# A change to a kernel

A Trainium2 kernel in raw Bass for eight cores. Each change is traced through the code before it is run; then its result is given, and at the end why.

## The reference

~~~python
import numpy as np
import jax
import jax.numpy as jnp
def _softmax(x, axis=-1):
    return jax.nn.softmax(x, axis=axis)
def _gelu(x):
    return jax.nn.gelu(x, approximate=True)
def _silu(x):
    return jax.nn.silu(x)
def _sigmoid(x):
    return jax.nn.sigmoid(x)
def _layernorm(x, axis=-1, eps=1e-5):
    m = jnp.mean(x, axis=axis, keepdims=True)
    v = jnp.var(x, axis=axis, keepdims=True)
    return (x - m) / jnp.sqrt(v + eps)
def _scatter_add(tgt, idx, src, axis=0):
    return tgt.at[idx].add(src)
def _segment_sum(src, seg, n):
    return jax.ops.segment_sum(src, seg, n)
kernel_name = 'mk_adaln_d1_jaxref_1024_7e81a6'
def setup_inputs(seed: int = 0):
    np.random.seed(seed)
    _w = jnp.asarray
    def _L0_attn_setup():
        import jax, jax.numpy as jnp
        import numpy as np
        K_HEADS = 16
        key = jax.random.key(seed)
        k1, k2 = jax.random.split(key)
        z = jax.random.normal(k1, (2, 2048, 1024), dtype=jnp.float32)
        W_qkv = jax.random.normal(k2, (3072, 1024), dtype=jnp.float32) * (1.0 / np.sqrt(1024))
        return {'z': z, 'W_qkv': W_qkv}
    _L0_attn_in = _L0_attn_setup()
    def _L0_ffn_setup():
        import jax, jax.numpy as jnp
        import numpy as np
        HIDDEN = 1024
        INNER = 4096
        def _weight_quant(w):
            scale = 1.0 / jnp.clip(jnp.mean(jnp.abs(w)), 1e-05)
            wq = jnp.clip(jnp.round(w * scale), -1.0, 1.0) / scale
            return w + jax.lax.stop_gradient(wq - w)
        def _act_quant(x):
            scale = 127.0 / jnp.clip(jnp.max(jnp.abs(x), axis=-1, keepdims=True), 1e-05)
            xq = jnp.clip(jnp.round(x * scale), -128.0, 127.0) / scale
            return x + jax.lax.stop_gradient(xq - x)
        def _bitlinear(x, w):
            return jnp.einsum('bsi,oi->bso', _act_quant(x), _weight_quant(w))
        key = jax.random.key(seed)
        k0, k1, k2, k3 = jax.random.split(key, 4)
        x = jax.random.normal(k0, (4, 2048, HIDDEN), dtype=jnp.float32)
        w_gate = jax.random.normal(k1, (INNER, HIDDEN), dtype=jnp.float32) / np.sqrt(HIDDEN)
        w_up = jax.random.normal(k2, (INNER, HIDDEN), dtype=jnp.float32) / np.sqrt(HIDDEN)
        w_down = jax.random.normal(k3, (HIDDEN, INNER), dtype=jnp.float32) / np.sqrt(INNER)
        return {'x': x, 'w_gate': w_gate, 'w_up': w_up, 'w_down': w_down}
    _L0_ffn_in = _L0_ffn_setup()
    _L0_c = _w((lambda *s: np.random.randn(*s).astype(np.float32) * 0.05)(8, 1024))
    _L0_wmod = _w((lambda *s: np.random.randn(*s).astype(np.float32) * 0.05)(1024, 6 * 1024) * (1024 ** -0.5))
    _d = {
        "L0_attn_z": _L0_attn_in["z"],
        "L0_attn_W_qkv": _L0_attn_in["W_qkv"],
        "L0_ffn_w_gate": _L0_ffn_in["w_gate"],
        "L0_ffn_w_up": _L0_ffn_in["w_up"],
        "L0_ffn_w_down": _L0_ffn_in["w_down"],
        "L0_c": _L0_c,
        "L0_wmod": _L0_wmod,
    }
    _x0 = _d["L0_attn_z"]
    _d["L0_attn_z"] = jax.random.normal(jax.random.fold_in(jax.random.key(seed), 1), (8, 2048, 1024), dtype=_x0.dtype)
    del _x0
    return _d
def reference(L0_attn_z, L0_attn_W_qkv, L0_ffn_w_gate, L0_ffn_w_up, L0_ffn_w_down, L0_c, L0_wmod):
    def _L0_attn_ref(z, W_qkv):
        import jax, jax.numpy as jnp
        import numpy as np
        K_HEADS = 16
        b, n, D = z.shape
        k = K_HEADS
        Dh = D // k
        qkv = jnp.einsum('bnd,ed->bne', z, W_qkv)
        qkv = qkv.reshape(b, n, k, 3, Dh).transpose(3, 0, 2, 1, 4)
        q, kk, v = (qkv[0], qkv[1], qkv[2])
        scale = 1.0 / jnp.sqrt(jnp.asarray(Dh, dtype=z.dtype))
        scores = jnp.einsum('bhnd,bhmd->bhnm', q, kk) * scale
        A = jax.nn.softmax(scores, axis=-1)
        out = jnp.einsum('bhnm,bhmd->bhnd', A, v)
        return out.transpose(0, 2, 1, 3).reshape(b, n, D)
    def _L0_ffn_ref(x, w_gate, w_up, w_down):
        import jax, jax.numpy as jnp
        import numpy as np
        HIDDEN = 1024
        INNER = 4096
        def _weight_quant(w):
            scale = 1.0 / jnp.clip(jnp.mean(jnp.abs(w)), 1e-05)
            wq = jnp.clip(jnp.round(w * scale), -1.0, 1.0) / scale
            return w + jax.lax.stop_gradient(wq - w)
        def _act_quant(x):
            scale = 127.0 / jnp.clip(jnp.max(jnp.abs(x), axis=-1, keepdims=True), 1e-05)
            xq = jnp.clip(jnp.round(x * scale), -128.0, 127.0) / scale
            return x + jax.lax.stop_gradient(xq - x)
        def _bitlinear(x, w):
            return jnp.einsum('bsi,oi->bso', _act_quant(x), _weight_quant(w))
        gate = jax.nn.silu(_bitlinear(x, w_gate))
        up = _bitlinear(x, w_up)
        return _bitlinear(gate * up, w_down)
    x = L0_attn_z
    mod = (_silu(L0_c) @ L0_wmod).reshape(L0_c.shape[0], 6, 1, -1)
    sa, ca, ga, sb, cb, gb = (mod[:, 0], mod[:, 1], mod[:, 2], mod[:, 3], mod[:, 4], mod[:, 5])
    ga = (2 * (ga >= 0) - 1) * jnp.maximum(jnp.abs(ga), 0.25)
    gb = (2 * (gb >= 0) - 1) * jnp.maximum(jnp.abs(gb), 0.25)
    h = _layernorm(x, axis=-1) * (1 + ca) + sa
    x = x + ga * _L0_attn_ref(h, L0_attn_W_qkv)
    h = _layernorm(x, axis=-1) * (1 + cb) + sb
    x = x + gb * _L0_ffn_ref(h, L0_ffn_w_gate, L0_ffn_w_up, L0_ffn_w_down)
    return x
~~~

## The kernel

This version passes the check below. Parts that the changes do not touch are left out, as marked.

~~~python
import numpy as np
import concourse.bass as bass
import concourse.mybir as mybir
from collections import deque
from concourse.bass_utils import run_bass_kernel_spmd
F32 = mybir.dt.float32
BF16 = mybir.dt.bfloat16
I32 = mybir.dt.int32
FP8 = mybir.dt.float8e4
AF = mybir.ActivationFunctionType
ALU = mybir.AluOpType
AX = mybir.AxisListType.X
D, T, NH, DH, NI = 1024, 2048, 16, 64, 4096
NP = NH // 2
NDB = D // 128
RND = 1.5 * 2.0 ** 23
EPS = 1e-5
ROOT = float(127 << 22)
TOP = 320.0
NPT = 8
class Lane:
    def __init__(self, nc, eng, name):
        self.e = eng
        self.sem = nc.alloc_semaphore("done_" + name)
        self.n = 0
        self.seen = {}
    def did(self, ins):
        ins.then_inc(self.sem, 1)
        self.n += 1
        return (self.sem, self.n)
    def need(self, *toks):
        for tok in toks:
            if tok is None:
                continue
            sem, val = tok
            if self.seen.get(id(sem), 0) < val:
                self.e.wait_ge(sem, val)
                self.seen[id(sem)] = val
class Flow:
    def __init__(self, nc, name):
        self.sem = nc.alloc_semaphore("dma_" + name)
        self.n = 0
    def go(self, lane, out, in_, **kw):
        lane.e.dma_start(out=out, in_=in_, **kw).then_inc(self.sem, 16)
        self.n += 16
        return (self.sem, self.n)
    def tok(self):
        return (self.sem, self.n) if self.n else None
def build_nc():
    nc = bass.Bass("TRN2", target_bir_lowering=False)
    PE, V = Lane(nc, nc.tensor, "pe"), Lane(nc, nc.vector, "dve")
    S, G = Lane(nc, nc.scalar, "act"), Lane(nc, nc.gpsimd, "pool")
    Y = Lane(nc, nc.sync, "sp")
    def din(name, shape, dt=F32):
        return nc.dram_tensor(name, shape, dt, kind="ExternalInput").ap()
    x_d = din("x", [T, D])
    xT_d = din("xT", [D, T])
    c_d = din("c", [1, D])
    wmod_d = din("wmodT", [6 * D, D])
    wqk_d = din("wqk", [NP * 128, 2048])
    wv_d = din("wv", [4 * 128, 2048])
    wg_d = din("wg", [128, 32768])
    wu_d = din("wu", [128, 32768])
    wd_d = din("wd", [128, 32768])
    identf_d = din("identf", [128, 128])
    onesf_d = din("onesf", [128, 128])
    onesb_d = din("onesb", [128, 128], BF16)
    bswap_d = din("bswap", [128, 128], BF16)
    cst_d = din("cst", [128, 4])
    x2_d = nc.dram_tensor("x2d", [4 * NP * 128, 512], F32, kind="Internal").ap()
    td_d = nc.dram_tensor("td", [128, 32768], FP8, kind="Internal").ap()
    out_d = nc.dram_tensor("outT", [D, T], F32, kind="ExternalOutput").ap()
    base = -(-nc.sbuf_base // 32) * 32
    KB = 1024
    def at(name, kb, shape, dt):
        return nc.alloc_sbuf_tensor_at(name, shape, dt, offset=base + int(kb * KB))[:]
    ident = at("ident", 0, [128, 128], F32)
    onesf = at("ones_f", 0.5, [128, 128], F32)
    onesb = at("ones_b", 1, [128, 128], BF16)
    bswap = at("b_swap", 1.25, [128, 128], BF16)
    cst = at("cst_s", 1.5, [128, 4], F32)
    modv = at("modv", 1.53125, [128, 48], F32)
    avec = at("avec", 1.71875, [128, 8], F32)
    bvec = at("bvec", 1.75, [128, 8], F32)
    gav = at("gav", 1.78125, [128, 8], F32)
    gbv = at("gbv", 1.8125, [128, 8], F32)
    gtmp = at("gtmp", 1.84375, [128, 16], F32)
    bns = at("bns", 1.90625, [128, 4 * 12], F32)
    bnm = at("bnm", 2.09375, [128, 8], F32)
    rstd = at("rstd", 2.125, [128, 8], F32)
    macc = at("macc", 206, [128, 96], F32)
    mstat = at("mstat", 2.34375, [128, 12], F32)
    nkm = at("nkm", 2.40625, [128, 16], F32)
    m1 = at("m1", 2.5625, [128, 16], F32)
    sc1 = at("sc1", 2.625, [128, 8], F32)
    sc2 = at("sc2", 2.65625, [128, 8], F32)
    o = 3
    tg = at("tg", o, [128, 32768], FP8)
    tu = at("tu", o + 32, [128, 32768], FP8)
    xin = [at("xin%d" % i, o + 4 * i, [128, 1024], F32) for i in range(8)]
    wm = [at("wm%d" % i, o + 32 + 4 * i, [128, 1024], F32) for i in range(6)]
    cB = at("cB", o + 56, [128, 1024], F32)
    mjunk = at("mjunk", o + 60, [128, 1024], F32)
    o = 67
    hA = at("hA", o, [128, NDB * T], BF16)
    o = 99
    Vt = [at("Vt%d" % i, o + 8 * i, [128, 32 * 128], BF16) for i in range(3)]
    Kz = [[at("Kz%d%d" % (i, h), o + 24 + 8 * i + 4 * h, [128, T], BF16) for h in range(2)]
          for i in range(2)]
    Qz = [[at("Qz%d%d" % (i, h), o + 40 + 2 * i + h, [128, 512], BF16) for h in range(2)]
          for i in range(3)]
    o = 145
    PT = [at("PT%d" % i, o + 2 * i, [128, 1024], BF16) for i in range(NPT)]
    o = 161
    wqk = [at("wqk%d" % i, o + 4 * i, [128, 2048], BF16) for i in range(2)]
    wv = at("wv", o + 8, [128, 2048], BF16)
    o = 173
    stg = [at("stg%d" % i, o + 4 * i, [128, 1024], F32) for i in range(4)]
    o = 189
    Rt = at("Rt", o, [128, 512], F32)
    Dt = at("Dt", o + 2, [128, 1024], F32)
    xr = [at("xr%d" % i, o + 6 + 2 * i, [128, 512], F32) for i in range(2)]
    sqn = [at("sqn%d" % i, o + 10 + i, [128, 512], BF16) for i in range(2)]
    yrt = at("yrt", o + 12, [128, 512], F32)
    tdo = [at("tdo%d" % i, o + 14 + i, [128, 1024], FP8) for i in range(2)]
    Dc = at("Dc", o + 16, [128, 32], F32)
    o = 67
    x2n = at("x2n", o, [128, 2048], F32)
    lb = [at("lb%d" % i, o + 8 + i, [128, 512], BF16) for i in range(2)]
    lq = [at("lq%d" % i, o + 10 + i, [128, 512], BF16) for i in range(2)]
    hq = [at("hq%d" % i, o + 12 + 4 * i, [128, 2048], BF16) for i in range(2)]
    lmu = at("lmu", o + 20, [128, 256], F32)
    lvr = at("lvr", o + 21, [128, 256], F32)
    lrs = at("lrs", o + 22, [128, 256], F32)
    alB = [at("alB%d" % i, o + 23 + i, [128, 256], F32) for i in range(2)]
    dg1 = at("dg1", o + 25, [128, 512], F32)
    lam = at("lam", o + 27, [128, 256], F32)
    s2B = at("s2B", o + 28, [128, 256], F32)
    gmB = [at("gmB%d" % i, o + 29 + i, [128, 256], F32) for i in range(2)]
    gup = [at("gup%d" % i, 99 + 32 * i, [128, 32 * 256], F32) for i in range(2)]
# ... lines 141 to 152 left out
    psS = nc.alloc_psum_tensor("psS", [128, 2048], F32)[:]
    psV = nc.alloc_psum_tensor("psV", [128, 1024], F32)[:]
    psA, psD = psV[:, 0:512], psV[:, 512:1024]
    psP = nc.alloc_psum_tensor("psP", [128, 1024], F32)[:]
    def bankS(i):
        return psS[:, i * 512:(i + 1) * 512]
    def bankP(i):
        return psP[:, i * 512:(i + 1) * 512]
# ... lines 161 to 163 left out
    for dst, src in [(cst, cst_d), (ident, identf_d), (onesf, onesf_d), (onesb, onesb_d),
                     (bswap, bswap_d)]:
        f_c.go(Y, dst, src)
    t_const = f_c.go(Y, cB, bass.AP(c_d.tensor, 0, [[0, 128], [1, D]]))
    for lane in (V, S, PE, G):
        lane.need(t_const)
# ... lines 170 to 172 left out
    wm_tok = {}
    modt = {}
    def mod_load(k):
        b = k % 6
        Y.need(wm_free[b])
        wm_tok[k] = f_wm[b].go(Y, wm[b], wmod_d[k * 128:(k + 1) * 128, :])
    mj = {"t": None}
    def mod_dot(k):
        b = k % 6
        V.need(wm_tok[k], t_silc, mj["t"])
        t = V.did(V.e.scalar_tensor_tensor(mjunk, wm[b], 1.0, cB, ALU.mult, ALU.mult,
                                           accum_out=modv[:, k:k + 1]))
        mj["t"] = wm_free[b] = modt[k] = t
    def gate_vec(dst, col):
        src = modv[:, col:col + 8]
        tq, uq = gtmp[:, 0:8], gtmp[:, 8:16]
        V.need(modt[col + 7], gate_vec_t[0])
        a = V.did(V.e.tensor_scalar(tq, src, 0.25, None, ALU.max))
        b = V.did(V.e.tensor_scalar(uq, src, -0.25, None, ALU.min))
# ... lines 192 to 203 left out
    def take_bank(b=None):
        if b is None:
            b = 1 if p_one[0] else p_next[0] % 2
            p_next[0] += 1
        PE.need(p_free[b])
        return b
    jobs = deque()
    job_state = {"cur": None, "due": 0.0}
    def job(n, needs, mm, after, cost):
        jobs.append((n, needs, mm, after))
        job_state["due"] += cost
    def run_jobs(budget):
        used = 0.0
        while used < budget:
            if job_state["cur"] is None:
                if not jobs:
                    return used
                n, needs, mm, after = jobs.popleft()
                needs()
                job_state["cur"] = [n, 0, mm, after, take_bank()]
            cur = job_state["cur"]
            ins, cost = cur[2](cur[1], bankP(cur[4]))
            cur[1] += 1
            used += cost
            job_state["due"] -= cost
            if cur[1] == cur[0]:
                tok = PE.did(ins)
                p_free[cur[4]] = cur[3](bankP(cur[4]), tok)
                job_state["cur"] = None
        return used
    f_wqk = [Flow(nc, "wqk%d" % i) for i in range(2)]
    f_wv = Flow(nc, "wv")
    wqk_tok, wv_tok = {}, {}
    wqk_free, wv_free = [None, None], [None]
    def load_wqk(c):
        G.need(wqk_free[c % 2])
        wqk_tok[c] = f_wqk[c % 2].go(G, wqk[c % 2], wqk_d[c * 128:(c + 1) * 128, :])
    def load_wv(p):
        G.need(wv_free[0])
        wv_tok[p] = f_wv.go(G, wv, wv_d[p * 128:(p + 1) * 128, :])
    exp_tok, s_tok, av_tok = {}, {}, {}
    k_tok, q_tok, v_tok = {}, {}, {}
    sq_free = [None, None]
    sq_n = [0]
    km_tok = {}
    def half(hd):
        return slice(64 * hd, 64 * hd + 64)
    def job_qk(c, w, n):
        wt = wqk[c % 2]
        if w:
            dst = [Kz[c % 2][h][half(h), n * 512:(n + 1) * 512] for h in range(2)]
            reader = s_tok.get((c - 2) * 64 + 63)
        else:
            dst = [Qz[(4 * c + n) % 3][h][half(h), :] for h in range(2)]
            reader = s_tok.get((4 * c + n - 3) * 16 + 15)
        sb = sq_n[0] % 2
        sq_n[0] += 1
        st = {}
        def needs():
            PE.need(wqk_tok[c])
        def mm(i, bank):
            return PE.e.matmul(bank, wt[:, (w * 8 + i) * 128:(w * 8 + i + 1) * 128],
                               hA[:, i * T + n * 512:i * T + (n + 1) * 512],
                               start=(i == 0), stop=(i == 7)), 1.0
        def after(bank, tok):
            wqk_free[c % 2] = tok
            V.need(tok, reader)
            V.did(V.e.tensor_copy(dst[0], bank[half(0), :]))
            t = V.did(V.e.tensor_copy(dst[1], bank[half(1), :]))
            if w:
                k_tok[(c, n)] = t
            else:
                st["q"] = t
            G.need(t, sq_free[sb])
            G.need(G.did(G.e.tensor_tensor(sqn[sb][half(0), :], dst[0], dst[0], ALU.mult)))
            st["sq"] = G.did(G.e.tensor_tensor(sqn[sb][half(1), :], dst[1], dst[1], ALU.mult))
            G.need(st["sq"])
            return t
        job(8, needs, mm, after, 8.0)
        def needs_n():
            PE.need(st["sq"])
        def mm_n(i, bank):
            return PE.e.matmul(bank, bswap, sqn[sb], start=True, stop=True), 1.0
        def after_n(bank, tok):
            sq_free[sb] = tok
            V.need(tok)
            if w:
                t = V.did(V.e.reduce_max(nkm[:, n:n + 1], bank, axis=AX))
                if n == 3:
                    V.need(t)
                    a = V.did(V.e.reduce_max(nkm[:, 4:5], nkm[:, 0:4], axis=AX))
                    V.need(a)
                    a = V.did(V.e.tensor_scalar(nkm[:, 5:6].bitcast(I32),
                                                nkm[:, 4:5].bitcast(I32), 0.5, ROOT,
                                                ALU.mult, ALU.add))
                    V.need(a)
                    km_tok[c] = V.did(V.e.tensor_scalar(nkm[:, 6 + c % 2:7 + c % 2], nkm[:, 5:6],
                                                        -1.0, None, ALU.mult))
                return t
            t = V.did(V.e.tensor_scalar(yrt.bitcast(I32), bank.bitcast(I32), 0.5, ROOT,
                                        ALU.mult, ALU.add))
            V.need(t, km_tok[c])
            col = nkm[:, 6 + c % 2:7 + c % 2]
            qz = Qz[(4 * c + n) % 3]
            V.did(V.e.tensor_scalar(qz[0][64:65, :], yrt[64:65, :], col[64:65, :], TOP,
                                    ALU.mult, ALU.add))
            q_tok[(c, n)] = V.did(V.e.tensor_scalar(qz[1][0:1, :], yrt[0:1, :], col[0:1, :], TOP,
                                                    ALU.mult, ALU.add))
            return t
        return lambda: job(1, needs_n, mm_n, after_n, 1.0)
    def job_v(p, u):
        def needs():
            PE.need(wv_tok[p])
        def mm(i, bank):
            k, db = i // 8, i % 8
            kt = 2 * u + k
            return PE.e.matmul(bank[:, k * 256:(k + 1) * 256],
                               hA[:, db * T + kt * 128:db * T + (kt + 1) * 128],
                               wv[:, db * 256:(db + 1) * 256],
                               start=(db == 0), stop=(db == 7)), 0.5
        def after(bank, tok):
            wv_free[0] = tok
            for j in range(2):
                c = 2 * p + j
                V.need(tok, av_tok.get((c - 3) * 64 + 63), ones_tok)
                dst = Vt[c % 3][:, u * 512:(u + 1) * 512].rearrange(
                    "p (k h e) -> p k h e", k=2, h=2)[:, :, :, 0:64]
                src = bank.rearrange("p (k j h e) -> p k j h e", k=2, j=2, h=2)[:, :, j, :, :]
                t = V.did(V.e.tensor_copy(dst, src))
                v_tok[(c, u)] = t
            return t
        job(16, needs, mm, after, 8.0)
    for i in range(3):
        G.did(G.e.memset(Vt[i], 1.0))
    for i in range(3):
        for h in range(2):
            G.did(G.e.memset(Qz[i][h], 0.0))
    for i in range(2):
        for h in range(2):
            ones_tok = G.did(G.e.memset(Kz[i][h], 0.0))
            G.need(ones_tok)
            row = 64 * (1 - h)
            ones_tok = G.did(G.e.memset(Kz[i][h][row:row + 1, :], 1.0))
            G.need(ones_tok)
    V.need(ones_tok)
    PE.need(ones_tok)
    load_wqk(0)
    load_wv(0)
    load_wqk(1)
    f_x = [Flow(nc, "x%d" % i) for i in range(8)]
    x_tok, x_free = {}, [None] * 8
    def x_load(t):
        Y.need(x_free[t % 8])
        x_tok[t] = f_x[t % 8].go(Y, xin[t % 8], x_d[t * 128:(t + 1) * 128, :])
    for k in range(6):
        mod_load(k)
    for t in range(4):
        x_load(t)
    for k in range(6, 16):
        mod_dot(k - 6)
        mod_load(k)
    for k in range(10, 16):
        mod_dot(k)
    V.need(modt[15])
    t_avec = V.did(V.e.tensor_scalar(avec, modv[:, 8:16], 1.0, None, ALU.add))
    for t in range(4, 8):
        x_load(t)
    bankS_free = [None] * 4
    bns_t = [None]
    for n in range(4):
        xt = []
        for i in range(4):
            t = n * 4 + i
            xs = xin[t % 8]
            V.need(x_tok[t], bns_t[0])
            V.e.bn_stats(bns[:, i * 12:i * 12 + 6], xs[:, 0:512])
            a = V.did(V.e.bn_stats(bns[:, i * 12 + 6:i * 12 + 12], xs[:, 512:1024]))
            V.need(a)
            xt.append(V.did(V.e.bn_aggr(bnm[:, 2 * i:2 * i + 2], bns[:, i * 12:i * 12 + 12])))
        bns_t[0] = xt[3]
        S.need(xt[3])
        var4 = bass.AP(bnm.tensor, 1, [[8, 128], [2, 4]])
        sd = S.did(S.e.activation(rstd[:, 0:4], var4, AF.Sqrt, bias=cst[:, 0:1]))
        V.need(sd)
        rs = V.did(V.e.reciprocal(rstd[:, 4:8], rstd[:, 0:4]))
        V.need(rs)
        for i in range(4):
            t = n * 4 + i
            xt[i] = V.did(V.e.tensor_scalar(xin[t % 8], xin[t % 8], bnm[:, 2 * i:2 * i + 1],
                                            rstd[:, 4 + i:5 + i], ALU.subtract, ALU.mult))
        PE.need(xt[3])
        last = [None, None]
        for db in range(8):
            b = db % 4
            PE.need(bankS_free[b])
            for i in range(4):
                t = n * 4 + i
                ins = PE.e.transpose(bankS(b)[:, i * 128:(i + 1) * 128],
                                     xin[t % 8][:, db * 128:(db + 1) * 128], ident)
            tp = PE.did(ins)
            dst = hA[:, db * T + n * 512:db * T + (n + 1) * 512]
            if db % 2:
                S.need(tp, t_avec)
                bankS_free[b] = last[0] = S.did(S.e.activation(
                    dst, bankS(b), AF.Identity, scale=avec[:, db:db + 1], bias=modv[:, db:db + 1]))
            else:
                V.need(tp, t_avec)
                bankS_free[b] = last[1] = V.did(V.e.tensor_scalar(
                    dst, bankS(b), avec[:, db:db + 1], modv[:, db:db + 1], ALU.mult, ALU.add))
        for i in range(4):
            x_free[(n * 4 + i) % 8] = tp
        if n < 2:
            for i in range(4):
                x_load(8 + n * 4 + i)
        if n == 0:
            for k in range(16, 22):
                mod_load(k)
        PE.need(last[0], last[1])
        norm_k = job_qk(0, 1, n)
        job_v(0, 2 * n)
        norm_k()
        job_v(0, 2 * n + 1)
        run_jobs(1e9)
    job_qk(0, 0, 0)()
    run_jobs(1e9)
    f_st = [Flow(nc, "stg%d" % i) for i in range(4)]
    st_free = [None] * 4
    st_n = [0]
    tern_tok = {}
    mean_tok = [None, None, None]
    p1_last = [None]
    f_td = [Flow(nc, "tdo%d" % i) for i in range(2)]
    bg = deque()
    def piece_mean(m, k):
        src = (wg_d, wu_d, wd_d)[m]
        st = {}
        def load():
            b = st["b"] = st_n[0] % 4
            st_n[0] += 1
            Y.need(st_free[b])
            st["t"] = f_st[b].go(Y, stg[b], src[:, k * 1024:(k + 1) * 1024])
        def red():
            b = st["b"]
            V.need(st["t"])
            st_free[b] = mean_tok[m] = V.did(V.e.reduce_sum(
                macc[:, m * 32 + k:m * 32 + k + 1], stg[b], axis=AX, apply_absolute_value=True))
        return load, [red]
    def piece_tern(m, k):
        src = (wg_d, wu_d, wd_d)[m]
        st = {}
        def load():
            b = st["b"] = st_n[0] % 4
            st_n[0] += 1
            Y.need(st_free[b])
            st["t"] = f_st[b].go(Y, stg[b], src[:, k * 1024:(k + 1) * 1024])
        def p1():
            b = st["b"]
            G.need(st["t"], scale_tok[m])
            t = G.did(G.e.tensor_scalar(stg[b], stg[b], mstat[:, 4 * m + 1:4 * m + 2], RND,
                                        ALU.mult, ALU.add))
            G.need(t)
            st["p1"] = G.did(G.e.tensor_scalar(stg[b], stg[b], RND + 1.0, RND - 1.0,
                                               ALU.min, ALU.max))
        def p2():
            b = st["b"]
            if m < 2:
                dst = (tg, tu)[m][:, k * 1024:(k + 1) * 1024]
            else:
                dst = tdo[k % 2]
                V.need(f_td[k % 2].tok())
            V.need(st["p1"])
            if m == 0:
                V.need(x_free[7])
            t = V.did(V.e.tensor_scalar(dst, stg[b], -RND, None, ALU.add, saturate=False))
            st_free[b] = tern_tok[(m, k)] = t
            if m == 2:
# ... lines 480 to 483 left out
    def job_scale(m):
        ms = mstat[:, 4 * m:4 * m + 4]
        def needs():
            V.need(mean_tok[m])
            t = V.did(V.e.reduce_sum(ms[:, 2:3], macc[:, m * 32:(m + 1) * 32], axis=AX))
            PE.need(t)
        def mm(i, bank):
            return PE.e.matmul(bank[:, 0:1], onesf, ms[:, 2:3], start=True, stop=True), 0.5
        def after(bank, tok):
            V.need(tok)
            t = V.did(V.e.tensor_scalar(ms[:, 0:1], bank[:, 0:1], 1.0 / (NI * D), 1e-5,
                                        ALU.mult, ALU.max))
            V.need(t)
            scale_tok[m] = V.did(V.e.reciprocal(ms[:, 1:2], ms[:, 0:1]))
            return t
        jobs.appendleft((1, needs, mm, after))
        job_state["due"] += 0.5
    def piece_mod(k):
        return (lambda: mod_load(k)), [lambda: mod_dot(k)]
    def vec_b():
        V.need(modt[39])
        vb_tok[0] = V.did(V.e.tensor_scalar(bvec, modv[:, 32:40], 1.0, None, ALU.add))
    vb_tok = [None]
    gv_tok = {}
    for m in range(2):
        for k in range(32):
            bg.append(piece_mean(m, k))
    bg.append((lambda: None, [lambda: job_scale(0)]))
    for k in range(24, 48):
        bg.append(piece_mod(k))
    bg.append((lambda: job_scale(1), [vec_b]))
    for m in range(2):
        for k in range(32):
            bg.append(piece_tern(m, k))
    for k in range(32):
        bg.append(piece_mean(2, k))
    bg.append((lambda: None, [lambda: job_scale(2)]))
    for k in range(32):
        bg.append(piece_tern(2, k))
    later = deque()
    def bg_tick(step, start=None):
        for _ in range(len(later)):
            when, part = later.popleft()
            if when <= step:
                part()
            else:
                later.append((when, part))
        if start and bg:
            load, parts = bg.popleft()
            load()
            for i, part in enumerate(parts):
                later.append((step + start + 3 * i, part))
    f_xr = [Flow(nc, "xr%d" % i) for i in range(2)]
    f_x2 = [Flow(nc, "x2s%d" % i) for i in range(2)]
# ... lines 538 to 542 left out
    def load_xr(g):
        c, q = g // 4, g % 4
        b = g % 2
        Y.need(f_x2[b].tok())
        xr_tok[g] = f_xr[b].go(Y, xr[b], xT_d[c * 128:(c + 1) * 128, q * 512:(q + 1) * 512])
    def emit_scores(s):
        g, kt = s // 16, s % 16
        c, q = g // 4, g % 4
        b = s % 2
        PE.need(s_free[b], k_tok[(c, kt // 4)], q_tok[(c, q)])
        for hd in range(2):
            ins = PE.e.matmul(bankS(2 * b + hd), Kz[c % 2][hd][:, kt * 128:(kt + 1) * 128],
                              Qz[g % 3][hd], start=True, stop=True)
        s_tok[s] = PE.did(ins)
    def emit_exp(s):
        b = s % 2
        S.need(s_tok[s], av_tok.get(s - NPT))
        exp_tok[s] = s_free[b] = S.did(S.e.activation(
            PT[s % NPT], psS[:, b * 1024:(b + 1) * 1024], AF.Exp, scale=0.125))
    def emit_av(s):
        g, kt = s // 16, s % 16
# ... lines 564 to 575 left out
    def finish_group(g):
# ... lines 577 to 586 left out
        V.need(t)
        V.did(V.e.tensor_tensor(Rt[lo, :], psA[lo, :], Dt[hi, 0:512], ALU.mult))
        t = V.did(V.e.tensor_tensor(Rt[hi, :], psD[lo, :], Dt[hi, 512:1024], ALU.mult))
        av_free[0] = den_free[0] = t
        V.need(t, xr_tok[g], gv_tok["a"])
        t = V.did(V.e.scalar_tensor_tensor(xr[b], Rt, gav[:, c:c + 1], xr[b], ALU.mult, ALU.add))
        Y.need(t)
        x2_tok[(c, q)] = f_x2[b].go(Y, x2_d[(q * NP + c) * 128:(q * NP + c + 1) * 128, :], xr[b])
# ... lines 595 to 601 left out
    def bc3(ap2, rep):
        return ap2.unsqueeze(1).broadcast_to([128, rep, ap2.shape[1]])
    def norm2_stages(g):
# ... lines 605 to 607 left out
        def load():
            for c in range(NP):
                Y.need(x2_tok[(c, q)])
            Y.need(ln["x2n_free"], wqk_free[0], wqk_free[1])
            src = bass.AP(x2_d.tensor, q * NP * 128 * 512 + off,
                          [[512, 128], [128 * 512, NP], [1, 256]])
            st["x"] = f_x2n.go(Y, x3, src)
        def cast(j):
            def f():
                b = j % 2
                S.need(st["x"], ln["lb"][b], ln["lq"][b])
                S.e.activation(lb[b], x2n[:, j * 512:(j + 1) * 512], AF.Copy)
                st["c%d" % j] = S.did(S.e.activation(lq[b], x2n[:, j * 512:(j + 1) * 512],
                                                     AF.Square))
            return f
# ... lines 623 to 637 left out
        def var():
            bank = bankP(st["b"])
            V.need(st["mm"])
            t = V.did(V.e.tensor_scalar(lmu, bank[:, 0:256], 1.0 / D, None, ALU.mult))
            V.need(t)
            t = V.did(V.e.tensor_mul(lrs, lmu, lmu))
            V.need(t)
            t = V.did(V.e.scalar_tensor_tensor(lvr, bank[:, 256:512], 1.0 / D, lrs,
                                               ALU.mult, ALU.subtract))
            p_free[st["b"]] = t
            S.need(t)
            st["sd"] = S.did(S.e.activation(lvr, lvr, AF.Sqrt, bias=cst[:, 0:1]))
        def apply1():
            V.need(st["sd"])
            t = V.did(V.e.reciprocal(lrs, lvr))
            V.need(t)
            a = V.did(V.e.tensor_mul(lmu, lmu, lrs))
            t = V.did(V.e.tensor_tensor(x3, x3, bc3(lrs, 8), ALU.mult))
            V.need(a, t)
            st["n"] = V.did(V.e.tensor_tensor(x3, x3, bc3(lmu, 8), ALU.subtract))
        def affine():
            S.need(st["n"], vb_tok[0])
            for c in range(8):
                sl = x2n[:, c * 256:(c + 1) * 256]
                t = S.did(S.e.activation(sl, sl, AF.Identity, scale=bvec[:, c:c + 1],
                                         bias=modv[:, 24 + c:25 + c]))
            st["h"] = t
        def absmax():
            V.need(st["h"], ln["lam"])
            st["am"] = V.did(V.e.tensor_reduce(lam, x2n.rearrange("p (c t) -> p t c", c=8),
                                               AX, ALU.max, apply_absolute_value=True))
        def maxT():
# ... lines 670 to 684 left out
            V.need(t)
            t = V.did(V.e.tensor_scalar(sc1[:, 0:2], sc1[:, 0:2], 127.0, None, ALU.mult))
            V.need(scale_tok[0])
            t = V.did(V.e.tensor_scalar(sc1[:, 2:4], mm1, mstat[:, 0:1], 1.0 / 127.0,
                                        ALU.mult, ALU.mult))
            V.need(t, ln["dg1"])
            for k in range(4):
                t = V.did(V.e.tensor_scalar(dg1[:, k * 128:(k + 1) * 128], ident,
                                            sc1[:, k:k + 1], None, ALU.mult))
            st["dg"] = t
        def spread():
# ... lines 696 to 703 left out
            V.need(st["h"])
            t = V.did(V.e.tensor_tensor(x3, x3, bc3(bankP(b)[:, 0:256], 8), ALU.mult))
            p_free[b] = t
            V.need(t, hq_free[g % 2])
            hq_tok[g] = ln["x2n_free"] = V.did(V.e.tensor_scalar(
                hq[g % 2], x2n, RND, RND, ALU.add, ALU.subtract))
        return [load, lambda: None, cast(0), cast(1),
                lambda: (stat(0)(), cast(2)()), lambda: (stat(1)(), cast(3)()),
# ... lines 712 to 715 left out
    for k in range(16, 24):
        mod_dot(k)
        if k < 18:
            mod_load(k + 6)
    gv_tok["a"] = gate_vec(gav, 16)
    def queue_group(c, q):
        todo = [(c, 0, q + 1)] if q < 3 else []
        if c + 1 < NP:
            todo += [(c + 1, 1, n) for n in ((0,), (1,), (2, 3), ())[q]]
            todo += [(c + 1, 0, 0)] if q == 3 else []
        more = [((c + 1) // 2, 2 * q + u) for u in range(2)] if c % 2 and c + 1 < NP else []
        norm = None
        for t in todo:
            nxt = job_qk(*t)
            if norm:
                norm()
# ... lines 732 to 739 left out
    LAST = 32 * 16
    av_due = deque(range(LAST))
    def due(s):
        return (s // 16) * 16 + 5.5 + 0.76 * (s % 16)
    side = deque()
    step = 0
    while av_due:
        s = step
        if s < LAST:
            g, kt = s // 16, s % 16
            c, q = g // 4, g % 4
            if kt == 0:
                run_jobs(1e9)
                queue_group(c, q)
                if q == 3 and c + 2 < NP:
# ... lines 755 to 761 left out
        if s < LAST:
            run_jobs(job_state["due"] / max(1, 15 - kt))
        if s >= 31 * 16:
            if not side and (0 not in hq_tok) and not gv["done"]:
# ... lines 766 to 768 left out
            if side:
                side.popleft()()
        bg_tick(s, 7 if (s % 16) in (0, 3, 5, 8, 11, 13) else None)
        step += 1
    while side:
        side.popleft()()
    for _ in range(30):
        bg_tick(step)
        step += 1
    run_jobs(1e9)
    gv_tok["b"] = gate_vec(gbv, 40)
    f_dt = [Flow(nc, "dt%d" % i) for i in range(3)]
# ... lines 781 to 794 left out
    def run_side(n):
        for _ in range(n):
            if side:
                side.popleft()()
    def emit_A(g, hook):
# ... lines 800 to 803 left out
        def second(i):
# ... lines 805 to 810 left out
            t = V.did(V.e.tensor_tensor(gb[:, i * 512:(i + 1) * 512], sg[b], bankS(2 + b),
                                        ALU.mult))
            sg_free[b] = u_free[b] = t
            gup_tok[(g, i)] = t
            if i % 4 == 3:
                V.need(t, ff["mab_free"], f_x2[0].tok(), f_x2[1].tok())
                v = gb[:, (i - 3) * 512:(i + 1) * 512].rearrange("p (o t) -> p t o", o=8)
                mab_tok[g] = V.did(V.e.tensor_reduce(
# ... lines 819 to 821 left out
        for i in range(16):
# ... lines 823 to 826 left out
            for o_ in range(2):
                for db in range(8):
                    w = ((2 * i + o_) * 8 + db) * 128
                    ins = PE.e.matmul(bankS(b)[:, o_ * 256:(o_ + 1) * 256], tg[:, w:w + 128],
                                      hq[g % 2][:, db * 256:(db + 1) * 256],
                                      start=(db == 0), stop=(db == 7))
            tG = PE.did(ins)
            PE.need(u_free[b])
            for o_ in range(2):
                for db in range(8):
                    w = ((2 * i + o_) * 8 + db) * 128
                    ins = PE.e.matmul(bankS(2 + b)[:, o_ * 256:(o_ + 1) * 256], tu[:, w:w + 128],
                                      hq[g % 2][:, db * 256:(db + 1) * 256],
                                      start=(db == 0), stop=(db == 7))
            tU = PE.did(ins)
            hq_free[g % 2] = tU
            V.need(tG, al_tok[g], sg_free[b])
            ty = V.did(V.e.tensor_tensor(
                sg[b].rearrange("p (o t) -> p o t", o=2),
                bankS(b).rearrange("p (o t) -> p o t", o=2), bc3(alB[g % 2], 2), ALU.mult))
            g_free[b] = al_free[g % 2] = ty
            S.need(ty)
# ... lines 849 to 853 left out
    def quant_stages(g):
        gb, gqb = gup[g % 2], gq[g % 2]
        st = {}
        def comb():
            V.need(mab_tok[g], ff["mab1"])
            st["m"] = ff["mab_free"] = V.did(V.e.reduce_max(
                mab1, mab.rearrange("p (j t) -> p t j", j=4), axis=AX))
        def maxT():
# ... lines 862 to 876 left out
            V.need(t)
            t = V.did(V.e.tensor_scalar(s2, s2, 127.0, None, ALU.mult))
            a = V.did(V.e.tensor_mul(gm, m2, m1[:, 2 * g:2 * g + 2]))
            V.need(a, scale_tok[1], scale_tok[2])
            a = V.did(V.e.tensor_scalar(gm, gm, mstat[:, 4:5], mstat[:, 8:9], ALU.mult, ALU.mult))
            V.need(a)
            a = V.did(V.e.tensor_scalar(gm, gm, 1.0 / (127.0 * 127.0), None, ALU.mult))
            V.need(a, ff["dg2"])
            for k in range(4):
                t = V.did(V.e.tensor_scalar(dg2[:, k * 128:(k + 1) * 128], ident,
                                            sc2[:, 2 + k:3 + k], None, ALU.mult))
            st["dg"] = t
        def spread():
            b = take_bank(1)
            PE.need(st["dg"])
            for k in range(4):
                ins = PE.e.matmul(bankP(b)[:, k * 128:(k + 1) * 128], onesf,
                                  dg2[:, k * 128:(k + 1) * 128], start=True, stop=True)
            ff["dg2"] = t = PE.did(ins)
            V.need(t, gm_free[g % 2])
            st["s2"] = V.did(V.e.tensor_copy(s2B, bankP(b)[:, 0:256]))
            p_free[b] = gm_tok[g] = V.did(V.e.tensor_copy(gmB[g % 2], bankP(b)[:, 256:512]))
        def quant(i):
            def f():
                b = i % 2
                V.need(st["s2"], ff["vq"][b], f_x2[0].tok(), f_x2[1].tok())
                t = V.did(V.e.tensor_tensor(
                    vq[b].rearrange("p (o t) -> p o t", o=2),
                    gb[:, i * 512:(i + 1) * 512].rearrange("p (o t) -> p o t", o=2),
                    bc3(s2B, 2), ALU.mult))
                S.need(t)
                t = S.did(S.e.activation(vq[b], vq[b], AF.Identity, bias=cst[:, 1:2]))
                G.need(t)
                ff["vq"][b] = gq_tok[(g, i)] = G.did(G.e.tensor_scalar(
                    gqb[:, i * 1024:i * 1024 + 512], vq[b], RND, None, ALU.subtract))
            return f
        return [comb, maxT, spread] + [quant(i) for i in range(16)]
    c_n = [0]
    cp = {"fin": [None, None], "ot": [None, None]}
    def c_loads(g, dp):
# ... lines 917 to 919 left out
        for k in range(2):
# ... lines 921 to 923 left out
            if n == 0:
                Y.need(f_td[0].tok(), f_td[1].tok(), *st_free)
            dt_tok[(g, d)] = (f_dt[b].go(Y, dt8[b], td_d[:, d * 4096:(d + 1) * 4096]), b)
        b = n % 3
        Y.need(f_out[b].tok())
        src = bass.AP(x2_d.tensor, (q * NP + 2 * dp) * 128 * 512 + off,
                      [[512, 128], [128 * 512, 2], [1, 256]])
        xo_tok[(g, dp)] = (f_xo[b].go(Y, xo[b].rearrange("p (k t) -> p k t", k=2), src), b)
    def emit_C(g, hook, nxt):
        gqb = gq[g % 2]
        for dp in range(4):
# ... lines 935 to 937 left out
            for k in range(2):
                d = 2 * dp + k
                tok, wb = dt_tok[(g, d)]
                PE.need(tok)
                for oc in range(32):
                    if k == 0 and oc % 2 == 0:
# ... lines 944 to 955 left out
            for k in range(2):
                d = 2 * dp + k
                t = V.did(V.e.scalar_tensor_tensor(
                    ot[b][:, k * 256:(k + 1) * 256], bank[:, k * 256:(k + 1) * 256],
                    gbv[:, d:d + 1], gmB[g % 2], ALU.mult, ALU.mult))
            (av_free, den_free)[b][0] = gm_free[g % 2] = t
            tok, xb = xo_tok[(g, dp)]
            G.need(t, tok)
            t = G.did(G.e.tensor_tensor(xo[xb], xo[xb], ot[b], ALU.add))
            cp["ot"][b] = t
            Y.need(t)
            q0 = g * 256
            dst = bass.AP(out_d.tensor, 2 * dp * 128 * T + q0, [[T, 128], [128 * T, 2], [1, 256]])
            f_out[xb].go(Y, dst, xo[xb].rearrange("p (k t) -> p k t", k=2))
        gq_free[g % 2] = tC
    def hook_A(i):
        run_side(2)
        if bg or later:
            bg_tick(step + 6 * hook_n[0], 5 if bg else None)
            run_jobs(1e9)
            hook_n[0] += 1
    hook_n = [0]
    def drain_side():
        while side:
            side.popleft()()
    def mixed(a, b):
        a, b = deque(a), deque(b)
        while a or b:
            if a:
                side.append(a.popleft())
            if b:
                side.append(b.popleft())
    def next_loads(g):
        def nxt(dp):
            if dp < 3:
                c_loads(g, dp + 1)
            elif g < 7:
                c_loads(g + 1, 0)
        return nxt
# ... lines 995 to 998 left out
    emit_A(1, hook_A)
    while bg or later:
        hook_A(0)
    c_loads(0, 0)
    for g in range(1, 8):
        drain_side()
        mixed(quant_stages(g), norm2_stages(g + 2) if g + 2 < 8 else [])
        emit_C(g - 1, lambda _: run_side(1), next_loads(g - 1))
        if g < 7:
# ... lines 1008 to 1010 left out
    for b in range(3):
        Y.need(f_out[b].tok())
    blk.__exit__(None, None, None)
    return nc
_cache = {}
def kernel(L0_attn_z, L0_attn_W_qkv, L0_ffn_w_gate, L0_ffn_w_up, L0_ffn_w_down,
# ... lines 1017 to 1020 left out
    B = z.shape[0]
    ac = np.ascontiguousarray
    W = np.asarray(L0_attn_W_qkv, f32).reshape(NP, 2, 3, DH, NDB, 128)
    W = W.transpose(2, 0, 5, 4, 1, 3).reshape(3, NP, 128, NDB, 128)
    wqk = ac(np.stack([W[0], W[1]], axis=2).reshape(NP * 128, 2048))
    wv = ac(W[2].reshape(4, 2, 128, NDB, 128).transpose(0, 2, 3, 1, 4).reshape(4 * 128, 2048))
    def ffn_in(w):
        return ac(np.asarray(w, f32).reshape(32, 128, NDB, 128).transpose(3, 0, 2, 1)
                  .reshape(128, 32768))
# ... lines 1030 to 1034 left out
    shared = {
# ... lines 1036 to 1039 left out
        "cst": np.tile(np.array([[EPS, RND, -RND, 0.0]], f32), (128, 1)),
# ... lines 1041 to 1045 left out
    for b in range(B):
# ... lines 1047 to 1049 left out
        m["c"] = ac(np.asarray(L0_c[b], f32).reshape(1, D))
        in_maps.append(m)
    res = run_bass_kernel_spmd(nc, in_maps, core_ids=list(range(B)))
    out = np.stack([ac(np.asarray(r["outT"]).T) for r in res.results])
    return out.astype(np.float32)
~~~

## The check

Each version is built for the chip and then run in the instruction-level simulator with its race detector on. The run must end, and the outputs must be finite and agree with the reference within bounds. A version can fail by a data race, a semaphore race, a deadlock, NaN or inf, wrong values, a read of memory that it has not written, or a refusal by the build. The simulator fills memory that was never written with NaN and refuses most reads of bytes that still belong to an earlier tile.

## Change 1, to the kernel above

~~~diff
--- before.py
+++ after.py
@@ -87,7 +87,7 @@
     gtmp = at("gtmp", 1.84375, [128, 16], F32)
     bns = at("bns", 1.90625, [128, 4 * 12], F32)
     bnm = at("bnm", 2.09375, [128, 8], F32)
-    rstd = at("rstd", 2.125, [128, 8], F32)
+    rstd = at("rstd", 2.125, [128, 12], F32)
     macc = at("macc", 206, [128, 96], F32)
     mstat = at("mstat", 2.34375, [128, 12], F32)
     nkm = at("nkm", 2.40625, [128, 16], F32)
@@ -267,7 +267,7 @@
                                start=(i == 0), stop=(i == 7)), 1.0
         def after(bank, tok):
             wqk_free[c % 2] = tok
-            V.need(tok, reader)
+            V.need(tok, reader, ones_tok)
             V.did(V.e.tensor_copy(dst[0], bank[half(0), :]))
             t = V.did(V.e.tensor_copy(dst[1], bank[half(1), :]))
             if w:
@@ -345,8 +345,6 @@
             row = 64 * (1 - h)
             ones_tok = G.did(G.e.memset(Kz[i][h][row:row + 1, :], 1.0))
             G.need(ones_tok)
-    V.need(ones_tok)
-    PE.need(ones_tok)
     load_wqk(0)
     load_wv(0)
     load_wqk(1)
@@ -359,39 +357,34 @@
         mod_load(k)
     for t in range(4):
         x_load(t)
-    for k in range(6, 16):
-        mod_dot(k - 6)
-        mod_load(k)
-    for k in range(10, 16):
-        mod_dot(k)
-    V.need(modt[15])
-    t_avec = V.did(V.e.tensor_scalar(avec, modv[:, 8:16], 1.0, None, ALU.add))
-    for t in range(4, 8):
-        x_load(t)
     bankS_free = [None] * 4
     bns_t = [None]
-    for n in range(4):
-        xt = []
+    stat_t, norm_t = {}, {}
+    def stats(n):
         for i in range(4):
-            t = n * 4 + i
-            xs = xin[t % 8]
-            V.need(x_tok[t], bns_t[0])
+            xs = xin[(n * 4 + i) % 8]
+            V.need(x_tok[n * 4 + i], bns_t[0])
             V.e.bn_stats(bns[:, i * 12:i * 12 + 6], xs[:, 0:512])
             a = V.did(V.e.bn_stats(bns[:, i * 12 + 6:i * 12 + 12], xs[:, 512:1024]))
             V.need(a)
-            xt.append(V.did(V.e.bn_aggr(bnm[:, 2 * i:2 * i + 2], bns[:, i * 12:i * 12 + 12])))
-        bns_t[0] = xt[3]
-        S.need(xt[3])
+            a = V.did(V.e.bn_aggr(bnm[:, 2 * i:2 * i + 2], bns[:, i * 12:i * 12 + 12]))
+        S.need(a)
         var4 = bass.AP(bnm.tensor, 1, [[8, 128], [2, 4]])
+        mu4 = bass.AP(bnm.tensor, 0, [[8, 128], [2, 4]])
         sd = S.did(S.e.activation(rstd[:, 0:4], var4, AF.Sqrt, bias=cst[:, 0:1]))
-        V.need(sd)
+        V.need(sd, norm_t.get(n - 1))
         rs = V.did(V.e.reciprocal(rstd[:, 4:8], rstd[:, 0:4]))
         V.need(rs)
+        bns_t[0] = stat_t[n] = V.did(V.e.scalar_tensor_tensor(
+            rstd[:, 8:12], mu4, -1.0, rstd[:, 4:8], ALU.mult, ALU.mult))
+    def normalize(n):
+        S.need(stat_t[n])
         for i in range(4):
-            t = n * 4 + i
-            xt[i] = V.did(V.e.tensor_scalar(xin[t % 8], xin[t % 8], bnm[:, 2 * i:2 * i + 1],
-                                            rstd[:, 4 + i:5 + i], ALU.subtract, ALU.mult))
-        PE.need(xt[3])
+            xs = xin[(n * 4 + i) % 8]
+            norm_t[n] = S.did(S.e.activation(xs, xs, AF.Identity, scale=rstd[:, 4 + i:5 + i],
+                                             bias=rstd[:, 8 + i:9 + i]))
+    def turn(n):
+        PE.need(norm_t[n])
         last = [None, None]
         for db in range(8):
             b = db % 4
@@ -402,7 +395,7 @@
                                      xin[t % 8][:, db * 128:(db + 1) * 128], ident)
             tp = PE.did(ins)
             dst = hA[:, db * T + n * 512:db * T + (n + 1) * 512]
-            if db % 2:
+            if db % 2 or db == 4:
                 S.need(tp, t_avec)
                 bankS_free[b] = last[0] = S.did(S.e.activation(
                     dst, bankS(b), AF.Identity, scale=avec[:, db:db + 1], bias=modv[:, db:db + 1]))
@@ -415,16 +408,42 @@
         if n < 2:
             for i in range(4):
                 x_load(8 + n * 4 + i)
-        if n == 0:
+        if n == 1:
             for k in range(16, 22):
                 mod_load(k)
         PE.need(last[0], last[1])
+    def project(n):
         norm_k = job_qk(0, 1, n)
+        if n == 0:
+            norm_q[0] = job_qk(0, 0, 0)
         job_v(0, 2 * n)
         norm_k()
         job_v(0, 2 * n + 1)
         run_jobs(1e9)
-    job_qk(0, 0, 0)()
+    norm_q = [None]
+    for k in range(6, 12):
+        mod_dot(k - 6)
+        mod_load(k)
+    for t in range(4, 8):
+        x_load(t)
+    stats(0)
+    normalize(0)
+    for k in range(12, 16):
+        mod_dot(k - 6)
+        mod_load(k)
+    for k in range(10, 16):
+        mod_dot(k)
+    V.need(modt[15])
+    t_avec = V.did(V.e.tensor_scalar(avec, modv[:, 8:16], 1.0, None, ALU.add))
+    turn(0)
+    for n in range(4):
+        if n < 3:
+            stats(n + 1)
+            normalize(n + 1)
+        project(n)
+        if n < 3:
+            turn(n + 1)
+    norm_q[0]()
     run_jobs(1e9)
     f_st = [Flow(nc, "stg%d" % i) for i in range(4)]
     st_free = [None] * 4
~~~

### Trace

**1. Hunks.**
- `rstd` grows from 8 to 12 fp32 columns.
- `job_qk.after` gains `ones_tok` in its V wait. The standalone `V.need(ones_tok)` and `PE.need(ones_tok)` go.
- The prologue is split into `stats`, `normalize` and `turn`. The normalisation moves from V to ACT in place on `xin`, with a new bias `rstd[:, 8:12]` built through `mu4`. `bns_t` now holds the token of that last V op.
- In `turn`, db 4 is evacuated by ACT (bankS 0). Loads of wm 16..21 move from n=0 to n=1.
- `project` holds the jobs. The Q job of (0,0) is queued at n=0 and its norm job after n=3, which changes the `sqn` slot numbering.
- Mod dots and loads are interleaved with `stats(0)`.

**2. Space for `rstd`.** Its offset is 2.125 KiB = 2176 B, and 12*4 = 48 B takes it to 2224. `bnm` ends at 2144+32 = 2176 and `mstat` starts at 2400. No printed tensor is hit. Lines 141 to 152 are left out.

**3. Removed waits.** Does anything touch Kz, Qz or Vt before the memsets end?
- V writes Kz/Qz in `after`, now behind `V.need(tok, reader, ones_tok)`. The row writes in `after_n` are later on V, and `job_v.after` already names `ones_tok`.
- `ones_tok` is the last memset's count on the Pool semaphore. A count of n needs all n increments, so the Vt and Qz memsets are covered too.
- PE reads Kz/Qz in `emit_scores` only after `k_tok`, `q_tok`, which are V tokens issued behind that wait. V tiles are published the same way by `v_tok`.
- Other early V writes (`mjunk` 63..67, `modv`, `bns`) lie outside 99..145 KiB. The removed waits are replaced.

**4. `stats(0)`.**
- V waits for `x_tok[0..3]`. Each `bn_aggr` follows `V.need(a)` on the second `bn_stats`, and VectorE is a FIFO.
- `S.need(a)` uses the fourth aggregate's count, which covers the other three.
- ACT writes `rstd[:, 0:4]`, V waits `sd`, and the reciprocal writes 4:8.
- After `V.need(rs)` the new op computes (mu * -1) * rstd into 8:12. `mu4` starts at 0 with row 8, step 2 and count 4, so it picks columns 0, 2, 4, 6: the means. `rs` is a later V count than the aggregates, so it covers `bnm` as well. All operands are [128,4] fp32 in SBUF starting at partition 0, which is legal.

**5. `stats(1)` against `normalize(0)`.** Can V overwrite scale or bias while ACT reads them?
- `V.need(sd, norm_t.get(0))` stands before the reciprocal, and `norm_t[0]` is the fourth activation's count. Columns 4:12 are safe.
- ACT's next `sd` rewrites 0:4. S has already waited `stat_t[0]`, which follows the reciprocal that read 0:4.
- `bn_aggr` of group 1 rewrites `bnm`: V waited `sd` of group 0, and `bns_t` covers the `mu4` reader.

**6. `normalize(n)`.** ACT computes rstd*x + (-mu*rstd), which is the old (x-mu)*rstd. `S.need(stat_t[n])` follows every `bn_stats` read, and those V reads waited for the DMA. The scale and bias are [128,1] SBUF operands, a form ScalarE accepts. PE waits `norm_t[n]` before the transposes.

**7. `xin` rotation.**
- `turn(0)` reads slots 0..3, sets `x_free`, and loads 8..11. `stats(1)` uses slots 4..7, already loaded.
- `turn(1)` frees 4..7 and loads 12..15. `stats(2)` reads 8..11 and `stats(3)` reads 12..15.
- Each reload waits `tp`, a PE token behind ACT's writes. `x_free[7]` at the end is the last turn's `tp`, as `p2` wants before overwriting through `tg`.

**8. `turn` banks.** Bank 0: db0 goes to V, then PE waits `bankS_free[0]`, then db4 goes to ACT. `last[0]` ends on db7 (ACT) and `last[1]` on db6 (V); both counts cover the earlier copies. `t_avec` follows dots 0..15, so `modv[:, 0:8]` is complete for ACT.

**9. Mod slots.** Dots 0..5 pair with loads 6..11, dots 6..9 with 12..15, then come dots 10..15. Load 16 goes to slot 4 and waits dot 10. Loads 16..21 issued at n=1 still precede `mod_dot(16)`. Every `mod_load` wait of Y points to V work earlier in V's own queue; `x_load(4..7)` stands behind load 11, which needs only dot 5, before `stats(0)`. `x_load(8)` waits for `turn(0)`, which needs nothing loaded later. No cycle appears.

**10. `sqn` slots.** `sb = sq_n[0] % 2` is taken at creation: K0→0, Q→1, K1→0, K2→1, K3→0. The Q norm matmul runs after K3. Is its `sqn[1]` still Q's?
- K2's `after` does `G.need(t, sq_free[1])`. `sq_free[1]` is still None, since only `after_n` sets it. Pool therefore overwrites Q's squares with K2's.
- The deferred `norm_q` then reads K2's squares. So `yrt` for (0,0) holds the norms of keys 1024..1535, not of queries 0..511. The content is really stale.

**11. Is that a race?** PE waited K2's `sq` in project(2), and `norm_q` is later on PE. K3 writes `sqn[0]`, after `sq_free[0]` from K1's norm. The next job has sq_n=5, slot 1, and waits `sq_free[1]` set by `norm_q`. All accesses are ordered.

**12. Does it change the result?**
- `yrt` feeds only `qz[0][64:65]` and `qz[1][0:1]`, multiplied by a Kz row of 1.0. It adds one constant per query to all 2048 scores.
- That is a softmax shift. Numerator and denominator share the same `PT`, so it cancels as long as the exponent stays in range.
- h is near unit normal and W has variance 1/1024, so head vectors of 64 entries have norms about 5 to 11, for keys and queries alike. With key maximum near 11, the exponent is 0.125*(s - 11*y + 320), with |s| about 45 at most. It lies from roughly 0.125*(-45-121+320) = 19 to 0.125*(45-55+320) = 39.
- e^39 is about 1e17, and the sum over 2048 keys about 1e20, which is finite in bf16 and fp32. The reciprocal is a normal number. The inner part of `finish_group` is left out, but the shift lies in the range correct query norms give elsewhere.

**13. Other effects of the early Q job.** `km_tok[0]` is set by K3's norm before `norm_q` runs, so `V.need(t, km_tok[c])` has a real token. `q_tok[(0,0)]` exists before step 0. Q's data rows in Qz[0] have no other writer in between. `wqk_free[0]` ends on K3's PE count, which is later than Q's. The 1e9 budget empties the queue and `due` sums as before.

**14. Weighing.** The riskiest new access is `norm_q`'s read of `sqn[1]`. It reads another job's squares, but the access is ordered by K2's PE wait and closed numerically by the shift cancelling in the softmax. Among the waits that close the remaining new accesses are `V.need(sd, norm_t.get(n - 1))`, `S.need(stat_t[n])` and `PE.need(norm_t[n])`. The forecast is that the version passes, with a small doubt about the shift range and the unseen lines.

Verdict before the run: it passes the check (chance of passing: 86 in 100).

### Result

The version produced NaN or inf.

~~~text
NonfiniteError: dt.float32@psS_set:[[2048, 128], [1, 1024]]_acted has 64 nonfinite elements, 0.048828125%
~~~

## Trying a fix

Step 10 found it: `sqn[1]` holds K2's squares when `norm_q` runs. The 64 elements are 0.048828125% of 128 x 1024, the extent `emit_exp` takes from `psS`. Step 12's range estimate cannot replace the query norm's bound. Q's squares need a slot kept until `norm_q`.

~~~diff
--- before.py
+++ after.py
@@ -257,5 +257,5 @@
             dst = [Qz[(4 * c + n) % 3][h][half(h), :] for h in range(2)]
             reader = s_tok.get((4 * c + n - 3) * 16 + 15)
-        sb = sq_n[0] % 2
+        sb = sq_n[0] % 2 if c or (n and not w) else 1 - w
         sq_n[0] += 1
         st = {}
~~~

K0 to K3 now share slot 0, each after the previous norm's `sq_free[0]`, and the first Q keeps slot 1 until `norm_q`. The count still reaches 5, so the next job takes slot 1 behind `norm_q`. With its own norm each query's exponent stays near or below 40. Reusing slot 0 adds no cycle, because each norm is queued before the next K job. The doubt left is that the message does not name the group. Chance of passing: 80 in 100.

The patched version passed the check.

The run confirms that with K0 to K3 in slot 0 and the first Q in slot 1 the outputs are finite and within bounds; the patched version was not run on a chip. The patch cures the fault and keeps the early Q job. It gives up only the alternation of slots in the prologue: K2's and K3's squares now each wait for the preceding K norm. The run does not show which group had overflowed.

## Why change 1 failed

The rule comes from the code. The exponent is 0.125*(q·k - y*kmax + `TOP`), sure to stay near or below 40 only if y is at least about that query's own |q|. Before the change `job_qk(0, 0, 0)()` queued Q's norm right behind Q's own job, so no other job could take its slot.

Likely arithmetic: `fold_in(key, 1)` yields the same key as `k2`, so on core 0 token t equals W row t times 32. Head 0's queries 0..63 and keys 64..127 then each hold one entry near 32. The matching pairs, one per query, score near 1024. With y near 8 and kmax near 33 the exponent is about 135, past fp32's limit near 88, at `s` = 0. With y near 33 it is about 32.

A chip would be harmed too: the stale value is fully ordered, and the overflow is plain arithmetic (not run).

The trace in hindsight. Step 12 went wrong. Step 10 had found the real overwrite, but step 12 dismissed it with "norms about 5 to 11, for keys and queries alike" and "|s| about 45 at most". Those figures assumed that x and `W_qkv` are independent; the trace did not check them against `setup_inputs`, where `W_qkv` is drawn with `k2` of `jax.random.split(key)` and x with `fold_in(jax.random.key(seed), 1)`.

Even without that detail, `after_n` shows why the norm is computed per query: the product with `col` bounds q·k for that query. Another vector's norm need not bound it, and a softmax shift cancels only while the exponentials stay finite. Step 14's "closed numerically by the shift cancelling" repeats the error. Step 11 holds: the accesses are ordered, so no race was reported.

To carry over. When a job that fills a two-slot buffer is separated from its reader, count the slots handed out in between and check that the reader's free token exists before reuse. If the stale value guards an exponent, require the bound itself, not an estimate from typical inputs.
